# A change to a kernel

A Trainium2 kernel in Tile. Each change is traced through the code before it is run; then its result is given, and at the end why.

## The inputs

From the reference program:

~~~python
kernel_name = 'mk_recurrent_d2_jaxref_r4_4890a3'
~~~

The reference program's inputs, by name, type and shape:

~~~text
L0_attn_x: float32 [4, 1024, 512]
L0_attn_Wqkv: float32 [512, 1536]
L0_attn_bqkv: float32 [1536]
L0_attn_Wout: float32 [512, 512]
L0_attn_bout: float32 [512]
L0_attn_slopes: float32 [16]
L0_ffn_w_fc: float32 [2048, 512]
L0_ffn_w_proj: float32 [512, 2048]
L1_attn_wq: float32 [512, 512]
L1_attn_wk: float32 [512, 512]
L1_attn_wv: float32 [512, 512]
L1_attn_wo: float32 [512, 512]
L1_ffn_wq_gate: int32 [1408, 512]
L1_ffn_s_gate: float32 [1408]
L1_ffn_wq_up: int32 [1408, 512]
L1_ffn_s_up: float32 [1408]
L1_ffn_wq_down: int32 [512, 1408]
L1_ffn_s_down: float32 [512]
~~~

## The kernel

This version passes the check below. Parts that the changes do not touch are left out, as marked.

~~~python
import math
from collections import deque
from contextlib import ExitStack
import numpy as np
import concourse.bass as bass
import concourse.tile as tile
from concourse import mybir
from concourse.masks import make_identity
from concourse._compat import with_exitstack
F32 = mybir.dt.float32
F32R = mybir.dt.float32r
I32 = mybir.dt.int32
AF = mybir.ActivationFunctionType
ALU = mybir.AluOpType
AX = mybir.AxisListType
P = 128
B, N, D = 4, 1024, 512
NT = B * N
H, HD = 16, 32
KD = D // P
NTILE = NT // P
BLK = 512
TPB = BLK // P
NBLK = NT // BLK
# ... lines 25 to 27 left out
QEPS = 1e-6
@with_exitstack
def kernel_body(ctx, tc, ins, out):
    nc = tc.nc
    PSUM = bass.MemoryType.PSUM
    const = ctx.enter_context(tc.tile_pool(name="const", bufs=1))
    dram = ctx.enter_context(tc.tile_pool(name="dram", bufs=1, space=bass.MemoryType.DRAM))
# ... lines 35 to 37 left out
    def big(name):
        return psum.tile([P, 2, 512], F32, tag="big", name=name)
    def acc(name):
        return psum.tile([P, 512], F32, tag="acc", name=name)
    def tr(name):
        return psum.tile([P, 4, P], F32, tag="tr", name=name)
    x1 = dram.tile([NT, D], F32, tag="x1", name="x1")
    x1_t = x1.rearrange("(t p) d -> t p d", p=P)
    s0 = dram.tile([NT, D], F32, tag="s0", name="s0")
    s0_t = s0.rearrange("(t p) d -> t p d", p=P)
    ident = const.tile([P, P], F32, tag="ident", name="ident")
    make_identity(nc, ident)
    ones = const.tile([P, P], F32, tag="ones", name="ones")
    nc.vector.memset(ones, 1.0)
    eps5 = const.tile([P, 1], F32, tag="eps5", name="eps5")
    nc.vector.memset(eps5, 1e-5)
    eps6 = const.tile([P, 1], F32, tag="eps6", name="eps6")
    nc.vector.memset(eps6, 1e-6)
    onesr = const.tile([P, P], F32R, tag="onesr", name="onesr")
    nc.vector.tensor_copy(onesr, ones)
    xpool = ctx.enter_context(tc.tile_pool(name="xn", bufs=2, reuse_waits="tile"))
    def xpair(name):
        return [xpool.tile([P, KD, BLK], F32, tag=f"xp{n}", name=f"{name}_{n}") for n in range(2)]
    es1 = ExitStack()
    w0 = es1.enter_context(tc.tile_pool(name="w0", bufs=1, reuse_waits="tile"))
    shared = ("wk", "wq", "wv", "wo")
    def shared_tile(tag, name):
        return w0.tile([P, KD, D], F32, tag=tag, name=name)
    layer0 = ctx.enter_context(ExitStack())
    st0 = [const.tile([P, TPB, 4], F32, tag=f"st0_{i}", name=f"st0_{i}") for i in range(NBLK)]
    st1 = const.tile([P, NTILE, 2], F32, tag="st1", name="st1")
    shift = const.tile([P, NTILE], F32, tag="shift", name="shift")
    one_i = const.tile([P, TPB], I32, tag="one_i", name="one_i")
    nc.vector.memset(one_i, 1)
    xnT_d = [dram.tile([KD, P, N], F32, tag=f"xnT{b}", name=f"xnT_d{b}") for b in range(B)]
    xp0_d = [
        [dram.tile([KD, P, BLK], F32, tag=f"xp0_{i}_{m}", name=f"xp0_d{i}_{m}") for m in range(2)]
        for i in range(NBLK)
    ]
    more_d = dram.tile([NBLK, BLK], F32, tag="more", name="more_d")
    def moments(pool, src, dst, name, pinned=False):
        n = src.shape[1] // 512
        bs = pool.tile([P, n, 6], F32, tag=f"bs{n}", name=f"bs_{name}")
        for c in range(n):
            seen = nc.vector.bn_stats(bs[:, c, :], src[:, c * 512 : (c + 1) * 512])
            if pinned:
                tc.keep_in_program_order(seen)
        nc.vector.bn_aggr(dst, bs.rearrange("p c s -> p (c s)"))
    def inv_std(v, eps):
        nc.scalar.activation(v, v, AF.Sqrt, bias=eps)
        nc.vector.reciprocal(v, v)
    def root(v, eps, pool, name, pinned=False):
        n = v.shape[1]
        w = pool.tile([P, 3, n], F32, tag="rw", name=f"rw_{name}")
        bits = pool.tile([P, n], I32, tag="rb", name=f"rb_{name}")
        first = nc.vector.tensor_scalar(w[:, 0, :], v, eps, None, ALU.add)
        if pinned:
            tc.keep_in_program_order(first)
        nc.vector.tensor_tensor(bits, w[:, 0, :].bitcast(I32), one_i, ALU.logical_shift_right)
        nc.vector.tensor_scalar(bits, bits, -1.0, 1597463007.0, ALU.mult, ALU.add)
        nc.vector.tensor_scalar(w[:, 0, :], w[:, 0, :], -0.5, None, ALU.mult)
        y = bits.bitcast(F32)
        for it in range(3):
            nc.vector.tensor_tensor(w[:, 1, :], y, y, ALU.mult)
            nc.vector.tensor_tensor(w[:, 1, :], w[:, 1, :], w[:, 0, :], ALU.mult)
            to = v if it == 2 else w[:, 2, :]
            nc.vector.scalar_tensor_tensor(to, w[:, 1, :], 1.5, y, ALU.add, ALU.mult)
            y = to
    def norm1(blk, pool):
        ts = slice(blk * TPB, (blk + 1) * TPB)
        root(st1[:, ts, 1], 1e-5, pool, f"n{blk}", True)
        nc.vector.scalar_tensor_tensor(
            shift[:, ts], st1[:, ts, 0], -1.0, st1[:, ts, 1], ALU.mult, ALU.mult
        )
    def transpose_to(dst, src, name, on_scalar):
        t = tr(f"tr_{name}")
        for k in range(4):
            nc.tensor.transpose(t[:, k, :], src[:, k * P : (k + 1) * P], ident)
        if on_scalar:
            nc.scalar.copy(dst, t)
        else:
            nc.vector.tensor_copy(dst, t)
    NH0 = FF0 // P
    f0w = layer0.enter_context(tc.tile_pool(name="f0w", bufs=1, reuse_waits="tile"))
    f0s = layer0.enter_context(tc.tile_pool(name="f0s", bufs=2, reuse_waits="tile"))
# ... lines 123 to 127 left out
    wpj = [f0w.tile([P, D], F32R, tag=f"wpj{c}", name=f"wpj{c}") for c in range(wpj0)]
# ... lines 129 to 135 left out
    gam = {n: f0w.tile([P, 4], F32, tag=f"gam_{n}", name=f"gam_{n}") for n in chunks}
    part0 = {n: f0w.tile([P, NH0], F32, tag=f"part_{n}", name=f"part_{n}") for n in chunks}
    def raw0(n, c, use):
        w = f0s.tile([P, D], F32, tag="raw", name=f"raw_{n}{c}_{use}")
        tc.keep_in_program_order(nc.sync.dma_start(out=w, in_=chunks[n][c]))
        return w
    def magnitude(n, c, w):
        tc.keep_in_program_order(
            nc.vector.tensor_reduce(
                part0[n][:, c : c + 1], w, AX.X, ALU.add, apply_absolute_value=True
            )
        )
    def thresholds(n):
        tot = tr(f"tot_{n}")[:, 0, :]
        nc.tensor.matmul(tot[:, :NH0], lhsT=ones, rhs=part0[n], start=True, stop=True)
        g = gam[n]
        nc.vector.tensor_reduce(g[:, 0:1], tot[:, :NH0], AX.X, ALU.add)
        nc.vector.tensor_scalar(g[:, 0:1], g[:, 0:1], 1.0 / (FF0 * D), None, ALU.mult)
        nc.vector.tensor_scalar(g[:, 1:2], g[:, 0:1], QEPS, 0.5, ALU.add, ALU.mult)
        nc.vector.tensor_scalar(g[:, 2:3], g[:, 1:2], -1.0, None, ALU.mult)
        nc.vector.tensor_scalar(g[:, 3:4], g[:, 0:1], 0.5, None, ALU.mult)
    def ternary(n, c, w):
        if n == "fc":
            k, j = divmod(c, FF0 // D)
            dst = wfc[k][:, j * D : (j + 1) * D]
        else:
            dst = wpj[c]
        neg = f0s.tile([P, D], F32, tag="neg", name=f"neg_{n}{c}", bufs=1)
        tc.keep_in_program_order(
            nc.vector.tensor_scalar(neg, w, gam[n][:, 2:3], None, ALU.is_lt)
        )
        nc.vector.scalar_tensor_tensor(dst, w, gam[n][:, 1:2], neg, ALU.is_gt, ALU.subtract)
    def weights0():
        jobs = [(magnitude, n, c) for n in chunks for c in range(NH0)]
        jobs += [(ternary, "fc", c) for c in range(NH0)] + [(ternary, "pj", c) for c in range(wpj0)]
        w = raw0(*jobs[0][1:], 0)
        for m, (job, n, c) in enumerate(jobs):
            nxt = raw0(*jobs[m + 1][1:], m + 1) if m + 1 < len(jobs) else None
            if m == 2 * NH0:
                for each in chunks:
                    thresholds(each)
            job(n, c, w)
            w = nxt
            yield
    xparts = {}
    def ffn_in(blk):
        xparts[blk] = xpair(f"xp_{blk}")
        for m in range(2):
            tc.keep_in_program_order(
                nc.sync.dma_start(out=xparts[blk][m], in_=xp0_d[blk][m].rearrange("k p n -> p k n"))
            )
    with ExitStack() as es:
        psum = es.enter_context(
            tc.tile_pool(name="psum0", bufs=2, space=PSUM, reuse_waits="tile")
        )
        wp = es.enter_context(tc.tile_pool(name="a0w", bufs=1, reuse_waits="tile"))
        p2 = es.enter_context(tc.tile_pool(name="a0", bufs=2, reuse_waits="tile"))
        xt = {}
        def load_x(blk):
            for i in range(TPB):
                t = blk * TPB + i
                xt[t] = p2.tile([P, D], F32, tag="x", name=f"x0_{t}", bufs=4)
                nc.sync.dma_start(out=xt[t], in_=x_t[t])
# ... lines 199 to 202 left out
        held = [w.rearrange("p k n -> p (k n)") for j in range(2) for w in xpair(f"wqkv{j}")]
        wqkv = [w[:, : 3 * D] for w in held]
        bqk = wp.tile([P, 8], F32, tag="bqk", name="bqk")
# ... lines 206 to 213 left out
        slb = wp.tile([P, H], F32, tag="slb", name="slb")
        nc.sync.dma_start(out=slb, in_=ins["slopes"].partition_broadcast(P))
        slp = wp.tile([P, 4], F32, tag="slp", name="slp")
        nc.sync.dma_start(out=slp, in_=ins["slopes_p"])
        bdmask = wp.tile([P, P], F32, tag="bdmask", name="bdmask")
        nc.sync.dma_start(out=bdmask, in_=ins["c_bdmask"])
        kj = wp.tile([P, 1], F32, tag="kj", name="kj")
# ... lines 221 to 223 left out
        wout = wp.tile([P, KD, D], F32, tag="wout", name="wout")
        nc.sync.dma_start(out=wout, in_=ins["Wout"].rearrange("(k p) n -> p k n", p=P))
        dec = wp.tile([P, H, P], F32, tag="dec", name="dec")
        qdec = held[0][:, 3 * D :].rearrange("p (g i) -> p g i", i=P)
        kdec = wp.tile([P, H], F32, tag="kdec", name="kdec")
        blkdec = wp.tile([P, 4], F32, tag="blkdec", name="blkdec")
        state = [wp.tile([P, TPB + 1, P], F32, tag=f"st{g}", name=f"state{g}") for g in range(4)]
        xnTs, vs, oTs = {}, {}, {}
        mores = {}
        def moments0(blk):
            st = st0[blk]
            for i in range(TPB):
                t = blk * TPB + i
                moments(p2, xt[t], st[:, i, 0:2], f"a{t}", True)
            nc.vector.tensor_copy(st[:, :, 2], st[:, :, 1])
            inv_std(st[:, :, 1], eps5)
            xnTs[blk] = p2.tile([P, KD, BLK], F32, tag="xnT", name=f"xnT0_{blk}")
            norms0(blk)
        def norms0(blk):
            st = st0[blk]
            nc.vector.tensor_tensor(st[:, :, 3], st[:, :, 1], st[:, :, 1], ALU.mult)
            nc.vector.tensor_tensor(st[:, :, 3], st[:, :, 3], st[:, :, 2], ALU.mult)
            inv_std(st[:, :, 3], eps6)
            nc.gpsimd.dma_start(out=more_d[blk].rearrange("(i p) -> p i", p=P), in_=st[:, :, 3])
        def scale(blk):
            more = mores[blk] = p2.tile([P, BLK], F32, tag="s", name=f"more_{blk}")
            tc.keep_in_program_order(
                nc.sync.dma_start(out=more, in_=more_d[blk].partition_broadcast(P))
            )
            for k in range(KD):
                x = xnTs[blk][:, k, :]
                tc.keep_in_program_order(nc.gpsimd.tensor_tensor(x, x, more, ALU.mult))
        def split(blk, k):
            x = xnTs[blk][:, k, :]
            hi = p2.tile([P, BLK], F32, tag="xn", name=f"hi_{blk}_{k}")
            tc.keep_in_program_order(nc.scalar.copy(hi.bitcast(F32R), x))
            tc.keep_in_program_order(
                nc.vector.tensor_tensor(x.bitcast(F32R), x, hi, ALU.subtract)
            )
            for m, part in enumerate((hi, x)):
                tc.keep_in_program_order(nc.gpsimd.dma_start(out=xp0_d[blk][m][k], in_=part))
        def turn0(blk, i):
            st = st0[blk]
            t = blk * TPB + i
            xn = p2.tile([P, D], F32, tag="xn", name=f"xn0_{t}")
            nc.vector.tensor_scalar(
                xn, xt.pop(t), st[:, i, 0:1], st[:, i, 1:2], ALU.subtract, ALU.mult
            )
            transpose_to(xnTs[blk][:, :, i * P : (i + 1) * P], xn, f"x0_{t}", True)
        def values(blk, i):
            if i == 0:
                vs[blk] = p2.tile([P, TPB, D], F32, tag="v", name=f"v0_{blk}")
            a = acc(f"v0ps_{blk}_{i}")
            for k in range(KD):
                nc.tensor.matmul(
                    a, lhsT=xnTs[blk][:, k, i * P : (i + 1) * P], rhs=wqkv[k][:, 2 * D : 3 * D],
                    start=(k == 0), stop=(k == KD - 1),
                )
            nc.vector.tensor_tensor(vs[blk][:, i, :], a, vb, ALU.add)
        def output(blk, i):
            a = acc(f"wo0_{blk}_{i}")
            for g in range(4):
                nc.tensor.matmul(
                    a, lhsT=oTs[blk, g][:, i * P : (i + 1) * P], rhs=wout[:, g, :],
                    start=(g == 0), stop=(g == 3),
                )
            s = p2.tile([P, D], F32, tag="s", name=f"s0_{blk}_{i}")
            nc.vector.tensor_tensor(s, a, boutb, ALU.add)
            nc.sync.dma_start(out=s0_t[blk * TPB + i], in_=s)
        def project(blk, g):
            nm = f"{blk}_{g}"
            qT = p2.tile([P, BLK], F32, tag="qT", name=f"qT0_{nm}")
            kT = p2.tile([P, BLK], F32, tag="kT", name=f"kT0_{nm}")
# ... lines 297 to 306 left out
            qd = p2.tile([P, TPB, P], F32, tag="qd", name=f"qd0_{nm}")
# ... lines 308 to 312 left out
        def used(blk):
            return TPB if blk % 2 == 0 else TPB - 1
        def turn_k(blk, g, kT):
# ... lines 316 to 320 left out
            kd = p2.tile([P, TPB, P], F32, tag="kd", name=f"kd0_{nm}", bufs=1)
# ... lines 322 to 351 left out
        def scores(blk, g, qT, kT):
# ... lines 353 to 363 left out
            for pair in range(2):
                pt = p2.tile([P, 2, TPB, P], F32, tag="pt", name=f"pt0_{nm}_{pair}", bufs=3)
# ... lines 366 to 373 left out
        def outs(blk, g, qd, pts):
# ... lines 375 to 392 left out
            oTs[blk, g] = p2.tile([P, BLK], F32, tag="oT", name=f"oT0_{nm}", bufs=6)
# ... lines 394 to 396 left out
        xnTs[0] = p2.tile([P, KD, BLK], F32, tag="xnT", name="xnT0_0")
        for i in range(TPB + 1):
            if i < TPB:
                bs = p2.tile([P, 1, 6], F32, tag="bs1", name=f"bs_a{i}")
# ... lines 401 to 412 left out
        with tc.tile_pool(name="decw", bufs=1) as dp:
            cst = dp.tile([P, 3, P], F32, tag="cst", name="cst")
# ... lines 415 to 470 left out
    with ExitStack() as es:
        pp = es.enter_context(
            tc.tile_pool(name="psumf0", bufs=1, space=PSUM, reuse_waits="tile")
        )
        p2 = es.enter_context(tc.tile_pool(name="f0", bufs=2, reuse_waits="tile"))
        def tr0(name):
            return pp.tile([P, KD, P], F32, tag="tr", name=name)
        hparts, sums, mvs, x1s, xnTp = {}, {}, {}, {}, {}
        for c in range(wpj0, NH0):
            wpj.append(p2.tile([P, D], F32R, tag=f"wpj{c}", name=f"wpj{c}", bufs=1))
        rows = p2.tile([P, D], F32, tag="rows", name="rows", bufs=1)
        before = None
        def hidden(blk, c):
            nonlocal before
            xp = xparts[blk]
            a = pp.tile([P, BLK], F32, tag="fc", name=f"fc_{blk}_{c}", bufs=2)
# ... lines 487 to 492 left out
            h = p2.tile([P, BLK], F32, tag="h", name=f"h_{blk}_{c}", bufs=3)
            nc.scalar.activation(h, a, AF.Gelu, scale=gam["fc"][:, 0:1])
            hp = [
                p2.tile([P, BLK], F32R, tag=f"hp{n}", name=f"hp{n}_{blk}_{c}", bufs=10)
# ... lines 497 to 499 left out
            sq = p2.tile([P, BLK], F32, tag="sq", name=f"sq_{blk}_{c}")
            nc.scalar.activation(sq, h, AF.Square)
            nc.vector.tensor_tensor(hp[1], h, hp[0].bitcast(F32), ALU.subtract)
            if c == 0:
                sums[blk] = p2.tile([P, 2, BLK], F32, tag="sums", name=f"sums_{blk}")
# ... lines 505 to 513 left out
        def stats(blk):
# ... lines 515 to 522 left out
            mv = mvs[blk] = p2.tile([P, 4, TPB], F32, tag="mv", name=f"mv_{blk}")
# ... lines 524 to 532 left out
        def proj(blk, i, c):
            t = blk * TPB + i
            if c == 0:
                ds[i] = pp.tile([P, D], F32, tag="pj", name=f"pj_{t}", bufs=5)
            for n in range(2):
                nc.tensor.matmul(
                    ds[i], lhsT=hparts[blk, c][n][:, i * P : (i + 1) * P], rhs=wpj[c],
                    start=(c == 0 and n == 0), stop=(c == NH0 - 1 and n == 1),
                )
        def gate(blk, i):
# ... lines 543 to 545 left out
            x = p2.tile([P, D], F32, tag="xl" if last else "xr", name=f"x0r_{t}")
            nc.sync.dma_start(out=x, in_=x_t[t])
            s = p2.tile([P, D], F32, tag="sl" if last else "s", name=f"s0_{t}")
            nc.sync.dma_start(out=s, in_=s0_t[t])
            sc = mv[:, 3, i : i + 1]
            y = p2.tile([P, D], F32, tag="y", name=f"y0_{t}")
            nc.vector.scalar_tensor_tensor(y, rows, mv[:, 0, i : i + 1], ds.pop(i), ALU.mult, ALU.add)
            th = x1s[t] = p2.tile([P, D], F32, tag="th", name=f"th0_{t}", bufs=5)
# ... lines 554 to 560 left out
        def turn_out(blk, i):
            t = blk * TPB + i
            if i == 0:
                xnTp[blk] = p2.tile([P, KD, BLK], F32, tag="xnTp", name=f"xnTp_{blk}", bufs=1)
            xn = p2.tile([P, D], F32, tag="xn", name=f"xn1_{t}")
            nc.scalar.activation(
                xn, x1s.pop(t), AF.Identity, bias=shift[:, t : t + 1], scale=st1[:, t, 1:2]
            )
            tp = tr0(f"tr_x1_{t}")
            for k in range(KD):
                nc.tensor.transpose(tp[:, k, :], xn[:, k * P : (k + 1) * P], ident)
            nc.scalar.copy(xnTp[blk][:, :, i * P : (i + 1) * P], tp)
            if i == TPB - 1:
                b, h = divmod(blk, 2)
                nc.sync.dma_start(
                    out=xnT_d[b].rearrange("k p n -> p k n")[:, :, h * BLK : (h + 1) * BLK],
                    in_=xnTp.pop(blk),
                )
        es.enter_context(tc.manual_schedule(engines={mybir.EngineType.PE}))
        W = {}
        for g in range(NH0 * NBLK + 2 + 2 * TPB):
            blk, c = divmod(g, NH0)
            if g == NH0 * NBLK:
                for n in ("wk", "wq", "wv"):
                    W[n] = shared_tile(n, n)
                    tc.keep_in_program_order(
                        nc.gpsimd.dma_start(
                            out=W[n], in_=ins[n + "T"].rearrange("(k p) n -> p k n", p=P)
                        )
                    )
            if blk < NBLK:
                if c == 1 and blk + 1 < NBLK:
                    ffn_in(blk + 1)
                hidden(blk, c)
                if blk == 0 and wpj0 + c < NH0:
                    ternary("pj", wpj0 + c, raw0("pj", wpj0 + c, "f"))
            for i in range(TPB):
                q = g - 2 - 2 * i
                if 0 <= q < NH0 * NBLK:
                    proj(q // NH0, i, q % NH0)
            if c == 0 and blk == 1:
                rps = tr0("rows_ps").rearrange("p k c -> p (k c)")
                for w in range(NH0):
                    nc.tensor.matmul(
                        rps, lhsT=onesr, rhs=wpj[w], start=(w == 0), stop=(w == NH0 - 1)
                    )
                nc.scalar.copy(rows, rps)
            if blk and c == 1:
                stats(blk - 1)
            if blk and c % 2 and c < 2 * TPB:
                gate(blk - 1, c // 2)
            if blk and c == 12:
                norm1(blk - 1, p2)
            if 0 < blk < NBLK and c >= 14:
                turn_out(blk - 1, c - 14)
            if blk >= 2 and c in (0, 2):
                turn_out(blk - 2, 2 + c // 2)
    layer0.close()
    s1 = dram.tile([NT, D], F32, tag="s1", name="s1")
    s1_t = s1.rearrange("(t p) d -> t p d", p=P)
    sg, su, sg2, sgu = [
        const.tile([P, NH1], F32, tag=n, name=n) for n in ("sg", "su", "sg2", "sgu")
# ... lines 623 to 627 left out
    w1 = es1.enter_context(tc.tile_pool(name="a1w", bufs=1, reuse_waits="tile"))
    needed = []
# ... lines 630 to 635 left out
    def weight(stage, pool, pinned=False):
# ... lines 637 to 639 left out
        if n == "down":
            src = ins["wq_downT"][c * P : (c + 1) * P, :].rearrange("p (k n) -> p k n", n=P)
        else:
            src = ins[f"wq_{n}T"][:, c * P : (c + 1) * P].rearrange("(k p) n -> p k n", p=P)
        load = nc.sync.dma_start(out=q, in_=src)
        j = m // 4
        if j not in fours:
            tag = quads[j] if j < len(quads) else f"wf{j}"
            fours[j] = pool.tile([P, KD, D], F32, tag=tag, name=f"wf{j}")
        w = ws[n, c] = fours[j][:, m % 4, :].bitcast(F32R).rearrange("p (k n) -> p k n", n=P)
        if pinned:
            tc.keep_in_program_order(load)
        def less():
            op = nc.vector.tensor_scalar(w, q, -128.0, None, ALU.add)
            if pinned:
                tc.keep_in_program_order(op)
        return less
    def parts1(blk, stage, pinned=False):
        b, h = divmod(blk, 2)
        xp = [a.bitcast(F32R) for a in xpair(f"xp1_{blk}")]
        for k in range(KD):
            xs = stage(f"xs_{blk}_{k}")
            each = [
                nc.sync.dma_start(out=xs, in_=xnT_d[b][k, :, h * BLK : (h + 1) * BLK]),
                nc.scalar.copy(xp[0][:, k, :], xs),
                nc.vector.tensor_tensor(
                    xp[1][:, k, :], xs, xp[0][:, k, :].bitcast(F32), ALU.subtract
                ),
            ]
            if pinned:
                for op in each:
                    tc.keep_in_program_order(op)
        return xp
    with ExitStack() as es:
        wp = es.enter_context(tc.tile_pool(name="a1c", bufs=1, reuse_waits="tile"))
        p2 = es.enter_context(tc.tile_pool(name="a1", bufs=2, reuse_waits="tile"))
        def ring(name):
            return pp.tile([P, 2, 512], F32, tag="ring", name=name, bufs=3)
        def acc1(name):
            return pp.tile([P, 512], F32, tag="acc1", name=name)
        TB = N // P
        QKS = 1.0 / math.sqrt(HD)
        xnTs, heads = {}, {}
        def load1(b):
            xnTs[b] = xpair(f"xnT1_{b}")
            for h in range(2):
                load = nc.sync.dma_start(
                    out=xnTs[b][h],
                    in_=xnT_d[b].rearrange("k p n -> p k n")[:, :, h * BLK : (h + 1) * BLK],
                )
                if b:
                    tc.keep_in_program_order(load)
        load1(0)
        cs = w1.tile([P, 2, N], F32, tag="cs", name="cs")
        nc.sync.dma_start(out=cs, in_=ins["c_rope"])
        twice = []
        second = wp.tile([P, 1], F32, tag="second", name="second")
        nc.sync.dma_start(out=second, in_=ins["c_second"])
        partner = []
        for i in range(2):
            m2 = wp.tile([P, TPB, P], F32, tag=f"m2_{i}", name=f"m2_{i}")
            nc.gpsimd.memset(m2, 0.0)
            twice.append(m2)
            rr = wp.tile([P, 512], F32, tag=f"rr_{i}", name=f"rr_{i}")
            nc.gpsimd.memset(rr, 0.0)
            partner.append(rr)
        def cols4(out, lhsT, rhs, start, stop):
            for r0 in range(0, P, HD):
                nc.tensor.matmul(
                    out[r0 : r0 + HD, :], lhsT=lhsT[:, r0 : r0 + HD], rhs=rhs,
                    start=start, stop=stop,
                )
        def late(i):
            t = NTILE - TPB + i
            x = p2.tile([P, D], F32, tag="x", name=f"x1_{t}", bufs=1)
            tc.keep_in_program_order(nc.sync.dma_start(out=x, in_=x1_t[t]))
            xn = p2.tile([P, D], F32, tag="xn", name=f"xn1_{t}", bufs=1)
            tc.keep_in_program_order(
                nc.scalar.activation(
                    xn, x, AF.Identity, bias=shift[:, t : t + 1], scale=st1[:, t, 1:2]
                )
            )
            return xn
        def late_turn(i, xn):
            cols = slice((TB - TPB + i) * P, (TB - TPB + i + 1) * P)
            tp = acc1(f"tr_x1_l{i}").rearrange("p (k c) -> p k c", c=P)
            for k in range(KD):
                nc.tensor.transpose(tp[:, k, :], xn[:, k * P : (k + 1) * P], ident)
            xt = p2.tile([P, KD, P], F32, tag="xt", name=f"xt_l{i}", bufs=1)
            nc.scalar.copy(xt, tp)
            nc.sync.dma_start(out=xnT_d[B - 1].rearrange("k p n -> p k n")[:, :, cols], in_=xt)
        def heads_in(b, g, bank):
            nm = f"{b}_{g}"
            v = p2.tile([P, TB, P], F32, tag="v", name=f"v1_{nm}", bufs=3)
            kT = p2.tile([P, N], F32, tag="wkT", name=f"wkT1_{nm}", bufs=3)
            qT = p2.tile([P, N], F32, tag="wqT", name=f"wqT1_{nm}", bufs=3)
            heads[b, g] = v, kT, qT
            def turned(n, dst, half):
                xnT = xnTs[b][half]
                a = bank(f"{n}1_{nm}_{half}")
                for k in range(KD):
                    for j in range(2):
                        part = slice(j * 256, (j + 1) * 256)
                        cols4(
                            a[:, part], W[n][:, k, g * P : (g + 1) * P], xnT[:, k, part], k == 0 and j == 0, k == KD - 1 and j == 1,
                        )
                        if k < KD - 1 or j == 0:
                            yield
                cols = slice(half * 512, (half + 1) * 512)
                raw = p2.tile([P, 512], F32, tag="raw", name=f"raw_{n}_{nm}_{half}")
                nc.scalar.copy(raw, a)
                rr = partner[half]
                for r0 in range(0, P, HD):
                    for d0, s0 in ((r0, r0 + HD // 4), (r0 + HD // 4, r0)):
                        nc.sync.dma_start(
                            out=rr[d0 : d0 + HD // 4, :], in_=raw[s0 : s0 + HD // 4, :]
                        )
                nc.vector.tensor_tensor(dst[:, cols], a, cs[:, 0, cols], ALU.mult)
                nc.gpsimd.tensor_tensor(rr, rr, cs[:, 1, cols], ALU.mult)
                nc.gpsimd.tensor_tensor(dst[:, cols], dst[:, cols], rr, ALU.add)
                yield
            def straight(half):
                xnT = xnTs[b][half]
                a = bank(f"v1ps_{nm}_{half}")
                for i in range(TPB):
                    for k in range(KD):
# ... lines 766 to 768 left out
                        )
                        if k % 2 and (k < KD - 1 or i < TPB - 1):
                            yield
                nc.scalar.copy(
                    v[:, half * TPB : (half + 1) * TPB, :], a.rearrange("p (c e) -> p c e", e=P)
                )
                yield
            return [turned(n, dst, half) for n, dst in (("wk", kT), ("wq", qT)) for half in range(2)] + [
                straight(half) for half in range(2)
            ]
        def total(z, part, kb, n):
            for h in range(4):
                nc.tensor.matmul(
                    z[h * HD : (h + 1) * HD, :], lhsT=ones[:, :HD], rhs=part[:, h, :],
                    start=(kb == 0), stop=(kb == n - 1),
                )
        def divide(u, yr, z):
            b, g, qh = u
            zs = p2.tile([P, 512], F32, tag="zs", name=f"zs_{b}_{g}_{qh}", bufs=1)
            nc.scalar.copy(zs, z)
            yT = p2.tile([P, 512], F32, tag=f"yT{qh}", name=f"yT_{b}_{g}_{qh}", bufs=5 + qh)
            for c in range(TPB):
                cols = slice(c * P, (c + 1) * P)
                nc.vector.reciprocal(zs[:, cols], zs[:, cols])
            nc.gpsimd.tensor_tensor(yT, yr, zs, ALU.mult)
            yTs[b][g, qh] = yT
        def wo_out(b, qh, yT, bank):
            def chain(i):
                a = bank(f"wo1_{b}_{i}")
                c0 = (i % TPB) * P
                for g in range(4):
                    for j in range(2):
                        cols = slice(j * 256, (j + 1) * 256)
                        cols4(
                            a[:, cols], yT[g, qh][:, c0 : c0 + P], W["wo"][:, g, cols],
                            g == 0 and j == 0, g == 3 and j == 1,
                        )
                        if g < 3 or j == 0:
                            yield
                so = p2.tile([P, D], F32, tag="so", name=f"so_{b}_{i}")
                nc.scalar.copy(so, a)
                nc.sync.dma_start(out=s1_t[b * TB + i], in_=so)
                yield
            return [chain(i) for i in range(qh * TPB, (qh + 1) * TPB)]
        spots = 0
        def spread(name):
            nonlocal spots
            spots += 1
            return ring(name)[:, 0, :] if spots % 2 else acc1(name)
        def advance(parts):
            nonlocal chain
            for _ in range(parts):
                if chain is not None:
                    next(chain)
        def top(u, j, pair, mx):
            b, g, qh = units[u]
            _, kT, qT = heads[b, g]
            qt, n = j // 2, j % 2
            sq = ring(f"sq_{u}_{j}_{pair}")
            q0 = qh * 512 + qt * P
            for hh in range(2):
                r = slice((2 * pair + hh) * HD, (2 * pair + hh + 1) * HD)
                nc.tensor.matmul(
                    sq[:, hh, :], lhsT=qT[r, q0 : q0 + P],
                    rhs=kT[r, n * 512 : (n + 1) * 512], start=True, stop=True,
                )
            nc.vector.tensor_reduce(mx[:, qt, 2 * pair : 2 * pair + 2, n], sq, AX.X, ALU.max)
        def turn_max(u):
            tp = ring(f"tr_m_{u}")[:, 0, :] if u == nu - 1 else acc1(f"tr_m_{u}")
            for i in range(TPB):
                nc.tensor.transpose(tp[:, i * P : (i + 1) * P], twice[u % 2][:, i, :], ident)
            mf = p2.tile([P, 512], F32, tag="mf", name=f"mf_{u}", bufs=1)
            nc.scalar.copy(mf, tp)
            mh = p2.tile([P, 512], F32R, tag="mh", name=f"mh_{u}", bufs=1)
            nc.scalar.copy(mh, mf)
            mTs[u] = p2.tile([P, 512], F32R, tag="mT", name=f"mT_{u}")
            nc.vector.scalar_tensor_tensor(
                mTs[u], mh.bitcast(F32), second, mf, ALU.mult, ALU.add
            )
        def expo(u, kb, pT):
            b, g, qh = units[u]
            _, kT, qT = heads[b, g]
            sks = [ring(f"sk_{u}_{kb}_{pair}") for pair in range(2)]
            for h in range(4):
                r = slice(h * HD, (h + 1) * HD)
                nc.tensor.matmul(
                    sks[h // 2][:, h % 2, :], lhsT=kT[r, kb * P : (kb + 1) * P],
                    rhs=qT[r, qh * 512 : (qh + 1) * 512], start=True, stop=False,
                )
            for h in range(4):
                r = slice(h * HD, h * HD + 2)
                nc.tensor.matmul(
                    sks[h // 2][:, h % 2, :], lhsT=onesr[r, :], rhs=mTs[u][r, :],
                    start=False, stop=True,
                )
            for pair in range(2):
                nc.scalar.activation(
                    pT[:, 2 * pair : 2 * pair + 2, :], sks[pair], AF.Exp, scale=QKS
                )
        def weigh(u, kb, pT, y):
            v = heads[units[u][0], units[u][1]][0]
            for h in range(4):
                r = slice(h * HD, (h + 1) * HD)
                nc.tensor.matmul(
                    y[r, :], lhsT=v[:, kb, r], rhs=pT[:, h, :],
                    start=(kb == 0), stop=(kb == TB - 1),
                )
        loaded = None
        def exps(e):
            if not 0 <= e < TB * nu:
                return
            u, kb = divmod(e, TB)
            pT = pTs[e] = p2.tile([P, 4, 512], F32, tag="pT", name=f"pT_{e}", bufs=3)
            expo(u, kb, pT)
            if u == nu - 2:
                return
            k0 = TB // 2 if u == nu - 1 else 0
            add = nc.vector if e + LAG >= TB * nu else nc.gpsimd
            if kb == k0 + 1:
                parts[u] = p2.tile([P, 4, 512], F32, tag="part", name=f"part_{u}")
                add.tensor_tensor(parts[u], pTs[e - 1], pT, ALU.add)
            elif kb > k0:
                add.tensor_tensor(parts[u], parts[u], pT, ALU.add)
        def raw1(name):
            return p2.tile([P, 512], F32, tag="raw", name=name)
        es.enter_context(tc.manual_schedule(engines={mybir.EngineType.PE}))
        units = [(b, g, qh) for b in range(B) for g in range(4) for qh in range(2)]
        nu, LAG = len(units), TB + 2
        yTs = {b: {} for b in range(B)}
        chain = None
        with tc.tile_pool(name="psumst", bufs=1, space=PSUM, reuse_waits="tile") as ps:
            banks = [ps.tile([P, 512], F32, tag=f"b{i}", name=f"first_{i}") for i in range(8)]
            firsts = [banks[i] for i in (0, 1, 5, 7, 4, 3)]
            for m, c in enumerate(heads_in(0, 0, lambda name: firsts.pop(0))):
                chain = c
                advance(8)
                if m == 3:
                    norm1(NBLK - 1, p2)
        pp = es.enter_context(
            tc.tile_pool(name="psuma", bufs=1, space=PSUM, reuse_waits="tile")
        )
        must, spare = deque(), deque()
        mx, mTs, pTs, ys, parts, lates, soon = {}, {}, {}, {}, {}, {}, {}
        for s in range(TB * nu + LAG + 1):
            e = s - LAG
            if s % (2 * TB) == 0 and s < TB * nu:
                assert not must
                n = s // (2 * TB) + 1
                if n < 4 * B:
                    b, g = divmod(n, 4)
                    must.extend(heads_in(b, g, acc1))
                    if g == 3 and b + 1 < B:
                        load1(b + 1)
                left = 2
            if s in soon and s < TB * nu:
                spare.extend(wo_out(*soon.pop(s), acc1))
            if s % 2 == 0:
                chain = None
                if spare and left and s < TB * nu:
                    chain = spare.popleft()
                    left -= 1
                elif must:
                    chain = must.popleft()
            if s == 2 * TB:
                W["wo"] = shared_tile("wo", "wo")
                tc.keep_in_program_order(
                    nc.sync.dma_start(
                        out=W["wo"], in_=ins["woT"].rearrange("(k p) n -> p k n", p=P)
                    )
                )
            if s % 4 == 0 and s // 4 < TPB:
                lates[s + 2] = s // 4, late(s // 4)
            if s < TB * nu:
                u, j = divmod(s, TB)
                if j == 0:
                    mx[u] = p2.tile([P, TPB, 4, 2], F32, tag="mx", name=f"mx_{u}")
                for pair in range(2):
                    top(u, j, pair, mx[u])
                if j == TB - 1:
                    m2 = twice[u % 2].rearrange("p q (h c) -> p q h c", c=HD)
                    for c in range(2):
                        nc.vector.tensor_reduce(m2[:, :, :, c], mx[u], AX.X, ALU.max, negate=True)
                    del mx[u]
            late_exp = s >= TB * nu
            if late_exp:
                exps(e)
            if 1 <= e <= TB * nu:
                u, kb = divmod(e - 1, TB)
                if kb == 0:
                    ys[u] = pp.tile([P, 512], F32, tag="y", name=f"y_{u}")
                weigh(u, kb, pTs[e - 1], ys[u])
                if u >= nu - 2:
                    if kb == 0:
                        z_last = acc1(f"z_{u}")
                    if u < nu - 1 or kb < TB // 2:
                        total(z_last, pTs[e - 1], kb, TB)
                pTs.pop(e - 2, None)
                if kb == TB - 1:
                    yr = p2.tile([P, 512], F32, tag="yr", name=f"yr_{u}", bufs=1)
                    nc.scalar.copy(yr, ys[u])
                    ys[u] = yr
                    if u == nu - 2:
                        divide(units[u], ys.pop(u), z_last)
                        soon[s] = units[u][0], units[u][2], yTs[B - 1]
            held = 0
            zu = (s - 4) // TB - 2
            if s % TB == 0 and 0 < s <= TB * nu:
                turn_max(s // TB - 1)
            elif s % TB == 4 and 0 <= zu < nu - 2:
                z = ring(f"z_{zu}")[:, 0, :] if zu == nu - 3 else acc1(f"z_{zu}")
                total(z, parts.pop(zu), 0, 1)
                divide(units[zu], ys.pop(zu), z)
                b, g, qh = units[zu]
                if g == 3:
                    soon[s + 4] = b, qh, yTs[b]
            elif s in lates:
                late_turn(*lates.pop(s))
            else:
                held = 1
                advance(1)
            if not late_exp:
                exps(e)
            advance(4 - held)
            if TB * nu - 12 <= s < TB * nu:
                nxt = weight(raw1, w0, True)
                if loaded:
                    loaded()
                loaded = nxt
                if s == TB * nu - 1:
                    loaded()
        soon = [*soon.values()]
        for new in soon:
            spare.extend(wo_out(*new, lambda name: ring(name)[:, 0, :]))
        for m, chain in enumerate(spare):
            advance(8)
            if m == 1:
                total(z_last, parts.pop(nu - 1), TB - 1, TB)
                divide(units[-1], ys.pop(nu - 1), z_last)
        xp1 = parts1(0, raw1, True)
        for chain in wo_out(*units[-1][::2], yTs[B - 1], spread):
            advance(8)
    def ffn1_slots():
        pp = es1.enter_context(
            tc.tile_pool(name="psumf1", bufs=1, space=PSUM, reuse_waits="tile")
        )
        wp = es1.enter_context(tc.tile_pool(name="f1w", bufs=1, reuse_waits="tile"))
        p2 = es1.enter_context(tc.tile_pool(name="f1", bufs=2, reuse_waits="tile"))
        es1.enter_context(tc.manual_schedule(engines={mybir.EngineType.PE}))
        def stage(name):
            return p2.tile([P, 512], F32, tag="stage", name=name, bufs=6)
        xp = xp1
        while len(ws) < len(needed):
            weight(stage, w0 if len(ws) < 4 * len(quads) else wp)()
        sdb = wp.tile([P, D], F32, tag="sdb", name="sdb")
        nc.sync.dma_start(out=sdb, in_=ins["s_down"].partition_broadcast(P))
        hparts, ds = {}, {}
        def gated(blk, c, xp):
            gu = []
            for n in ("gate", "up"):
                a = pp.tile([P, BLK], F32, tag="gu", name=f"{n}_{blk}_{c}", bufs=3)
                for k in range(KD):
                    for m in range(2):
                        nc.tensor.matmul(
                            a, lhsT=ws[n, c][:, k, :], rhs=xp[m][:, k, :],
                            start=(k == 0 and m == 0), stop=(k == KD - 1 and m == 1),
                        )
                gu.append(a)
            h = p2.tile([P, BLK], F32, tag="h", name=f"h1_{blk}_{c}", bufs=3)
            nc.scalar.activation(h, gu[0], AF.Tanh, scale=sg2[:, c : c + 1])
            nc.vector.scalar_tensor_tensor(h, h, 1.0, gu[0], ALU.add, ALU.mult)
            nc.vector.scalar_tensor_tensor(h, h, sgu[:, c : c + 1], gu[1], ALU.mult, ALU.mult)
            hp = [
                p2.tile([P, BLK], F32R, tag=f"hp{n}", name=f"hp1{n}_{blk}_{c}", bufs=10)
                for n in range(2)
            ]
            nc.scalar.copy(hp[0], h)
            nc.vector.tensor_tensor(hp[1], h, hp[0].bitcast(F32), ALU.subtract)
            hparts[blk, c] = hp
        def down(blk, i, c):
            if c == 0:
                ds[i] = pp.tile([P, D], F32, tag="dn", name=f"dn_{blk}_{i}", bufs=5)
            w = ws["down", c].rearrange("p k n -> p (k n)")
            for n in range(2):
                nc.tensor.matmul(
                    ds[i], lhsT=hparts[blk, c][n][:, i * P : (i + 1) * P], rhs=w,
                    start=(c == 0 and n == 0), stop=(c == NH1 - 1 and n == 1),
                )
        def gate(blk, i):
            t = blk * TPB + i
            s = p2.tile([P, D], F32, tag="s", name=f"s1_{t}", bufs=4)
            nc.sync.dma_start(out=s, in_=s1_t[t])
            x = p2.tile([P, D], F32, tag="x", name=f"x2_{t}", bufs=4)
            nc.sync.dma_start(out=x, in_=x1_t[t])
            z = p2.tile([P, D], F32, tag="z", name=f"z1_{t}", bufs=4)
            th = p2.tile([P, D], F32, tag="th", name=f"th1_{t}", bufs=4)
# ... lines 1064 to 1074 left out
        most = const.tile([P, len(order)], F32, tag="most", name="most")
        for g in range(NH1 * NBLK + 2 + 2 * TPB):
# ... lines 1077 to 1097 left out
            if m == len(order):
                over = const.tile([P, 1], F32, tag="over", name="over")
                nc.vector.tensor_reduce(over, most, AX.X, ALU.max)
            if m == len(order) + 2:
                tot = pp.tile([P, BLK], F32, tag="gu", name="tr_over", bufs=3)[0:1, :P]
                nc.tensor.transpose(tot, over, ident)
                top = const.tile([1, 1], F32, tag="top", name="top")
                nc.vector.tensor_reduce(top, tot, AX.X, ALU.max)
                nc.vector.tensor_scalar(top, top, 4095.5, None, ALU.is_gt)
                again = const.tile([1, 1], I32, tag="again", name="again")
                nc.vector.tensor_copy(again, top)
        return again
    def ffn1_whole():
        nonlocal psum
        psum = es1.enter_context(
            tc.tile_pool(name="psum1w", bufs=2, space=PSUM, reuse_waits="tile")
        )
        wp = es1.enter_context(tc.tile_pool(name="f1ww", bufs=1, reuse_waits="tile"))
        p2 = es1.enter_context(tc.tile_pool(name="f1wp", bufs=2, reuse_waits="tile"))
        sg = wp.tile([P, NH1], F32, tag="sg", name="sgw")
        nc.sync.dma_start(out=sg, in_=ins["s_gate"])
        su = wp.tile([P, NH1], F32, tag="su", name="suw")
        nc.sync.dma_start(out=su, in_=ins["s_up"])
        sdb = wp.tile([P, D], F32, tag="sdb", name="sdbw")
        nc.sync.dma_start(out=sdb, in_=ins["s_down"].partition_broadcast(P))
        sg2 = wp.tile([P, NH1], F32, tag="sg2", name="sg2w")
        nc.vector.tensor_scalar(sg2, sg, 0.5, None, ALU.mult)
        sgu = wp.tile([P, NH1], F32, tag="sgu", name="sguw")
        nc.vector.tensor_tensor(sgu, sg2, su, ALU.mult)
        wg, wu, wd = [], [], []
        def weight(n, c, src, lst):
            q = p2.tile([P, KD, P], I32, tag="wint", name=f"{n}_int{c}w", bufs=4)
            nc.sync.dma_start(out=q, in_=src)
            w = wp.tile([P, KD, P], F32, tag=f"w{n}{c}", name=f"w{n}{c}w")
            nc.vector.tensor_scalar(w, q, -128.0, None, ALU.add)
            lst.append(w)
# ... lines 1134 to 1142 left out
        def prep2(blk):
            for i in range(TPB):
                t = blk * TPB + i
                x2[t] = p2.tile([P, D], F32, tag="x", name=f"x2_{t}w", bufs=8)
                nc.sync.dma_start(out=x2[t], in_=x1_t[t])
            xnT = p2.tile([P, KD, BLK], F32, tag="xnT", name=f"xnT2_{blk}w")
            for i in range(TPB):
                t = blk * TPB + i
                xn = p2.tile([P, D], F32, tag="xn", name=f"xn2_{t}w")
                nc.gpsimd.tensor_scalar(
                    xn, x2[t], st1[:, t, 0:1], st1[:, t, 1:2], ALU.subtract, ALU.mult
                )
                tp = tr(f"tr_x2_{t}w")
                for k in range(KD):
                    nc.tensor.transpose(tp[:, k, :], xn[:, k * P : (k + 1) * P], ident)
                nc.scalar.copy(xnT[:, :, i * P : (i + 1) * P], tp)
            return xnT
        def gated(blk, xnT):
            hs = []
            for c in range(NH1):
# ... lines 1163 to 1169 left out
                h = p2.tile([P, BLK], F32, tag="h", name=f"h1_{blk}_{c}w", bufs=13)
                nc.scalar.activation(h, gu[:, 0, :], AF.Tanh, scale=sg2[:, c : c + 1])
                nc.vector.scalar_tensor_tensor(h, h, 1.0, gu[:, 0, :], ALU.add, ALU.mult)
                nc.vector.scalar_tensor_tensor(
                    h, h, sgu[:, c : c + 1], gu[:, 1, :], ALU.mult, ALU.mult
                )
                hs.append(h)
            return hs
        def down(blk, hs):
            for i in range(TPB):
                t = blk * TPB + i
                s = p2.tile([P, D], F32, tag="s", name=f"s1_{t}w")
# ... lines 1182 to 1188 left out
                z = p2.tile([P, D], F32, tag="z", name=f"z1_{t}w")
                nc.vector.tensor_tensor(z, d, sdb, ALU.mult)
                th = p2.tile([P, D], F32, tag="th", name=f"th1_{t}w")
                nc.scalar.activation(th, z, AF.Tanh, scale=0.5)
                nc.vector.scalar_tensor_tensor(th, th, 1.0, z, ALU.add, ALU.mult)
                nc.vector.scalar_tensor_tensor(th, th, 0.5, s, ALU.mult, ALU.mult)
                nc.gpsimd.tensor_tensor(th, th, x2.pop(t), ALU.add)
                nc.sync.dma_start(out=out_t[t], in_=th)
        xnT = prep2(0)
# ... lines 1198 to 1208 left out
def _constants():
    f32 = np.float32
    j = np.arange(P)
    diff = j[None, :] - j[:, None]
    decay = np.stack([np.maximum(diff, 0), diff >= 0, np.broadcast_to(j, (P, P))], 1).astype(f32)
    bdmask = (j[:, None] // HD == j[None, :] // HD).astype(f32)
    kj = (P - j).astype(f32)[:, None]
    half, quarter = HD // 2, HD // 4
    inv = (f32(1.0) / f32(10000.0) ** (np.arange(0, HD, 2, dtype=f32) / f32(HD))).astype(f32)
    ang = np.arange(N, dtype=f32)[:, None] * inv[None, :]
    rope = np.zeros((P, 2, N), f32)
    for f in range(P):
        i = f % HD
        if i >= half:
            rope[f, 0] = 1.0
            continue
        low = i < quarter
        rope[f, 0] = np.cos(ang[:, i])
        rope[f, 1] = -np.sin(ang[:, i]) if low else np.sin(ang[:, i])
    second = -(j % HD == 1).astype(f32)[:, None]
    return {"c_decay": decay, "c_bdmask": bdmask, "c_kj": kj, "c_second": second, "c_rope": rope}
def kernel(
    L0_attn_x, L0_attn_Wqkv, L0_attn_bqkv, L0_attn_Wout, L0_attn_bout, L0_attn_slopes,
    L0_ffn_w_fc, L0_ffn_w_proj, L1_attn_wq, L1_attn_wk, L1_attn_wv, L1_attn_wo,
    L1_ffn_wq_gate, L1_ffn_s_gate, L1_ffn_wq_up, L1_ffn_s_up, L1_ffn_wq_down, L1_ffn_s_down,
):
    import concourse.bacc as bacc
    from concourse.bass_utils import run_bass_kernel_spmd
    a = np.asarray
    bqkv = a(L0_attn_bqkv)
    given = {
        "x": a(L0_attn_x).reshape(NT, D),
        "Wqkv": a(L0_attn_Wqkv),
        "bqk": bqkv[: 2 * D].reshape(8, P).T,
        "bv": bqkv[2 * D :],
        "Wout": a(L0_attn_Wout),
        "bout": a(L0_attn_bout),
        "slopes": a(L0_attn_slopes),
        "slopes_p": np.repeat(a(L0_attn_slopes), HD).reshape(4, P).T,
        "w_fcT": a(L0_ffn_w_fc).T,
        "w_projT": a(L0_ffn_w_proj).T,
        "wqT": a(L1_attn_wq).T,
        "wkT": a(L1_attn_wk).T,
        "wvT": a(L1_attn_wv).T,
        "woT": a(L1_attn_wo).T,
        "wq_gateT": a(L1_ffn_wq_gate).T,
        "wq_upT": a(L1_ffn_wq_up).T,
        "wq_downT": a(L1_ffn_wq_down).T,
        "s_gate": a(L1_ffn_s_gate).reshape(NH1, P).T,
        "s_up": a(L1_ffn_s_up).reshape(NH1, P).T,
        "s_down": a(L1_ffn_s_down),
        **_constants(),
    }
    nc = bacc.Bacc("TRN2", target_bir_lowering=False, num_devices=1)
    arrays, ins = {}, {}
    for name, v in given.items():
        v = np.ascontiguousarray(v)
        arrays[f"in_{name}"] = v
        ins[name] = nc.dram_tensor(
            f"in_{name}", v.shape, mybir.dt.from_np(v.dtype), kind="ExternalInput"
        ).ap()
    out = nc.dram_tensor("out", (NT, D), F32, kind="ExternalOutput").ap()
    with tile.TileContext(nc) as tc:
        kernel_body(tc, ins, out)
    r = run_bass_kernel_spmd(nc, [arrays], core_ids=[0])
    return r.results[0]["out"].reshape(B, N, D)
~~~

## The check

Each version is built for the chip and then run in the instruction-level simulator with its race detector on. The run must end, and the outputs must be finite and agree with the reference within bounds. A version can fail by a data race, a semaphore race, a deadlock, NaN or inf, wrong values, a read of memory that it has not written, or a refusal by the build. The simulator fills memory that was never written with NaN and refuses most reads of bytes that still belong to an earlier tile. Tile gives a tile its slot at its first write; tiles of one tag take their slots in the order in which the code first writes them, while other ready work may be reordered; a deadlock over slots is found when the kernel is built. The race detector takes semaphore waits and drains, with what follows from them, as order. Queue order serves between TensorE's matmuls and transposes, except in the row-tile case below; on another engine it does not order a compute instruction's write after an earlier compute instruction's read, whatever the distance. It also counts as data races, when nothing orders them, two engines on one PSUM bank and 32-partition quadrant, reads included; two matmuls from different row tiles of one tiling mode into one bank and quadrant; and two Pool instructions in which different Q7 cores both read or both write the same 16 partitions, the cores being counted from each operand's start partition. A wait on an engine's compute instruction covers its earlier compute instructions. Most reads of SBUF or PSUM bytes last written under another tensor's name are refused, padding included.

## Change 1, to the kernel above

~~~diff
--- before.py
+++ after.py
@@ -53,6 +53,8 @@
     nc.vector.memset(eps5, 1e-5)
     eps6 = const.tile([P, 1], F32, tag="eps6", name="eps6")
     nc.vector.memset(eps6, 1e-6)
+    less128 = const.tile([P, 1], F32, tag="less128", name="less128")
+    nc.vector.memset(less128, -128.0)
     onesr = const.tile([P, P], F32R, tag="onesr", name="onesr")
     nc.vector.tensor_copy(onesr, ones)
     xpool = ctx.enter_context(tc.tile_pool(name="xn", bufs=2, reuse_waits="tile"))
@@ -650,9 +652,12 @@
         if pinned:
             tc.keep_in_program_order(load)
         def less():
-            op = nc.vector.tensor_scalar(w, q, -128.0, None, ALU.add)
             if pinned:
-                tc.keep_in_program_order(op)
+                tc.keep_in_program_order(
+                    nc.scalar.activation(w, q, AF.Identity, bias=less128)
+                )
+            else:
+                nc.vector.tensor_scalar(w, q, -128.0, None, ALU.add)
         return less
     def parts1(blk, stage, pinned=False):
         b, h = divmod(blk, 2)
@@ -693,8 +698,6 @@
         cs = w1.tile([P, 2, N], F32, tag="cs", name="cs")
         nc.sync.dma_start(out=cs, in_=ins["c_rope"])
         twice = []
-        second = wp.tile([P, 1], F32, tag="second", name="second")
-        nc.sync.dma_start(out=second, in_=ins["c_second"])
         partner = []
         for i in range(2):
             m2 = wp.tile([P, TPB, P], F32, tag=f"m2_{i}", name=f"m2_{i}")
@@ -837,14 +840,8 @@
             tp = ring(f"tr_m_{u}")[:, 0, :] if u == nu - 1 else acc1(f"tr_m_{u}")
             for i in range(TPB):
                 nc.tensor.transpose(tp[:, i * P : (i + 1) * P], twice[u % 2][:, i, :], ident)
-            mf = p2.tile([P, 512], F32, tag="mf", name=f"mf_{u}", bufs=1)
-            nc.scalar.copy(mf, tp)
-            mh = p2.tile([P, 512], F32R, tag="mh", name=f"mh_{u}", bufs=1)
-            nc.scalar.copy(mh, mf)
             mTs[u] = p2.tile([P, 512], F32R, tag="mT", name=f"mT_{u}")
-            nc.vector.scalar_tensor_tensor(
-                mTs[u], mh.bitcast(F32), second, mf, ALU.mult, ALU.add
-            )
+            nc.scalar.copy(mTs[u], tp)
         def expo(u, kb, pT):
             b, g, qh = units[u]
             _, kT, qT = heads[b, g]
@@ -946,9 +943,12 @@
                     top(u, j, pair, mx[u])
                 if j == TB - 1:
                     m2 = twice[u % 2].rearrange("p q (h c) -> p q h c", c=HD)
-                    for c in range(2):
-                        nc.vector.tensor_reduce(m2[:, :, :, c], mx[u], AX.X, ALU.max, negate=True)
-                    del mx[u]
+                    m1 = p2.tile([P, TPB, 4], F32, tag="m1", name=f"m1_{u}")
+                    nc.vector.tensor_reduce(m1, mx.pop(u), AX.X, ALU.max, negate=True)
+                    nc.scalar.copy(m2[:, :, :, 0].bitcast(F32R), m1)
+                    nc.gpsimd.tensor_tensor(
+                        m2[:, :, :, 1], m1, m2[:, :, :, 0], ALU.subtract
+                    )
             late_exp = s >= TB * nu
             if late_exp:
                 exps(e)
@@ -972,7 +972,7 @@
                         soon[s] = units[u][0], units[u][2], yTs[B - 1]
             held = 0
             zu = (s - 4) // TB - 2
-            if s % TB == 0 and 0 < s <= TB * nu:
+            if s % TB == 1 and TB < s <= TB * nu + 1:
                 turn_max(s // TB - 1)
             elif s % TB == 4 and 0 <= zu < nu - 2:
                 z = ring(f"z_{zu}")[:, 0, :] if zu == nu - 3 else acc1(f"z_{zu}")
@@ -1225,8 +1225,7 @@
         low = i < quarter
         rope[f, 0] = np.cos(ang[:, i])
         rope[f, 1] = -np.sin(ang[:, i]) if low else np.sin(ang[:, i])
-    second = -(j % HD == 1).astype(f32)[:, None]
-    return {"c_decay": decay, "c_bdmask": bdmask, "c_kj": kj, "c_second": second, "c_rope": rope}
+    return {"c_decay": decay, "c_bdmask": bdmask, "c_kj": kj, "c_rope": rope}
 def kernel(
     L0_attn_x, L0_attn_Wqkv, L0_attn_bqkv, L0_attn_Wout, L0_attn_bout, L0_attn_slopes,
     L0_ffn_w_fc, L0_ffn_w_proj, L1_attn_wq, L1_attn_wk, L1_attn_wv, L1_attn_wo,
~~~

### Trace

1. The hunks, in order.
 - Constants: `less128`, a [P, 1] F32 tile in `const`, is set to -128.0 by VectorE.
 - `weight.less`: the pinned form becomes a ScalarE Identity activation with `bias=less128`; the unpinned form stays on VectorE.
 - Attention setup: `second` and its load go.
 - `turn_max`: `mf`, `mh` and the VectorE combination go; `mTs[u]` (F32R, tag `mT`) is now copied straight from PSUM `tp`.
 - Main loop, `j == TB - 1`: two reduces into `m2` become one reduce into `m1` (new tag in `p2`), a ScalarE copy into column 0 as F32R, and a GpSimd subtract into column 1.
 - Main loop dispatch: `turn_max` moves from `s % TB == 0` to `s % TB == 1`. PSUM tag touched: `acc1` (`ring` for the last unit).
 - `_constants`: `c_second` goes.

2. `less128`. Its memset precedes every use in program order and Tile tracks the tile. The input `q` is an int32 stage tile or bitcast; the output `w` is an F32R view. The Trainium skill gives ACTIVATE as `func(scale * in + bias)` in fp32, with the bias a per-partition operand. Integers up to 255 less 128 are exact. The definition of `q` is left out (lines 637 to 639), but the old VectorE op read the same `q` as a number. The next load into the `raw` slot waits on this reader through the tile's release. Nothing wrong here.

3. Removal of `second`. Its only reader was the removed `scalar_tensor_tensor` in `turn_max`. `_constants` feeds `given` through `**_constants()`, so the `ins` entry vanishes along with its only user. No dangling name is printed.

4. `m1` and `m2`. `mx[u]` is [P, 4, 4, 2]; reducing along X gives [P, 4, 4], the shape of `m1`. `mx.pop(u)` replaces the `del`. Column 0 becomes the rounded -max; column 1 becomes `m1 - m2[..., 0]`, the remainder. GpSimd touches SBUF only. Does the transpose read unwritten columns? `nc.gpsimd.memset(m2, 0.0)` fills the other 30 of each 32. Values: `expo` multiplies rows h*32 and h*32+1 of `mTs` by ones, so hi + lo is added, and the F32R copy leaves an already rounded hi alone. Previously both rows held the whole -max and row 1 had the rounded value subtracted, which is the same sum. The arithmetic agrees.

5. Is `mTs[u]` ready for `expo`? TB = 8, nu = 4*4*2 = 32, LAG = 10. Unit u's first `expo` is at e = 8u, so s = 8u + 10. `turn_max(u)` is at s = 8(u + 1) + 1 = 8u + 9. First: s = 9 against 10. Middle, u = 15: 129 against 130. Last, u = 31: s = 257, allowed by `s <= TB * nu + 1`, against 258. It is one step earlier each time. `twice[u % 2]` is rewritten at s = 8(u + 2) + 7, well after its read.

6. Does the new branch displace another? `lates` keys are 2, 6, 10, 14; the z branch needs s % 8 == 4. Neither is 1 modulo 8. At s % 8 == 0 the `else` now runs `advance(1)` then `advance(3)`; at s % 8 == 1 `turn_max` runs, then `advance(4)`. Each chain still receives four parts on its even step and four on its odd step, eight in all, so no chain is left unfinished.

7. How many `acc1` slots are there? `pp` is opened with `bufs=1`, and `acc1` passes no `bufs`. `ring` has bufs=3 of 4 KiB, six banks; `acc1` one bank; `y` one bank; that is eight, the whole of PSUM. So `acc1` has exactly one slot. Chains from `heads_in(b, g, acc1)` and `wo_out(..., acc1)` use that same slot.

8. Who holds `acc1` at s = 9? At s = 0, n = 1 and `must.extend(heads_in(b, g, acc1))` adds six chains: four `turned` and two `straight`. `spare` is empty then. Even steps 0, 2, 4, 6, 8 take chains one to five. The chain taken at s = 8 is `straight(0)`:
 - its first `next` runs `a = bank(f"v1ps_{nm}_{half}")` and its first matmuls;
 - it yields at each odd k except the final one, seven times, and once more after `nc.scalar.copy(...)`, eight parts in all.
 At s = 8 it gets `advance(1)` and `advance(3)`: four parts, half its matmuls. Its bank has been written and not finished.

9. At s = 9, before any further `advance`, `turn_max(0)` runs. u = 0 is not nu - 1 = 31, so `tp = acc1("tr_m_0")`. The four `nc.tensor.transpose(tp[...])` are its first write and need the single `acc1` slot. That slot is freed only after all accessors of the `v1ps` tile: the remaining matmuls and the ScalarE copy. Those come from the `advance(4)` after `turn_max` in the same step, so they follow the transposes in code order.

10. Could TensorE run the remaining chain matmuls first? The loop runs under `es.enter_context(tc.manual_schedule(engines={mybir.EngineType.PE}))`, entered before the loop, which takes PE order from the program. The transposes then stand ahead of the matmuls that would release their slot, and each waits on the other. Had the scheduler been free on PE, the chain could have been finished first; with the order fixed, it cannot.

11. Did the earlier position avoid this? At s = 8 `turn_max` ran before the new chain's first `next`, and the chain from s = 6 had received its eighth part at s = 7. The z branch (s % 8 == 4) and `late_turn` (2, 6, 10, 14) are likewise on even steps, before the first `advance`. Every other `acc1` user falls between two chains; only the moved one falls inside. Old order: chain complete, transposes, next chain. New order: half a chain, transposes, other half.

12. Is s = 9 an isolated case? At s = 16 a new batch of `must` starts, so s = 17 meets another half-finished chain. The final call at s = 257 uses `ring` and has no such conflict. The cycle at s = 9 is enough.

13. Weighing. The arithmetic, operands and `mTs` timing hold up. The `acc1` conflict does not depend on a schedule: one slot, a half-built tile, and a PE order that puts the new tile's first write ahead of the old tile's last. `heads_in` is partly left out, but its printed yields already place the chain mid-way at s = 9. The forecast is a slot deadlock found when the kernel is built, ahead of any run.

Verdict before the run: it deadlocks (chance of passing: 4 in 100).

### Result

The version deadlocked.

~~~text
DeadlockException: Deadlock detected!
Tile tr_m_0_9507 (needed by I-9508, InstMatmult from kernel.py::842) is waiting for a slot of tag 'acc1' of pool 'psuma' (bufs=1); all of that tag's slots are held by v1ps_0_1_0_9466.
If the tiles on a line above must be live at the same time, raise bufs= for their tag or give some of them another tag.
  line 1270, in kernel: with tile.TileContext(nc) as tc:
~~~

## Trying a fix

Steps 7 to 10 found it: `tr_m_0` (line 842) is turned at s = 9, while `v1ps_0_1_0`, half built at s = 8, holds the one slot of `acc1`. A repair can give the moved transposes a slot that no half-built chain holds; `ring` has three.

~~~diff
--- before.py
+++ after.py
@@ -838,5 +838,5 @@
             nc.vector.tensor_reduce(mx[:, qt, 2 * pair : 2 * pair + 2, n], sq, AX.X, ALU.max)
         def turn_max(u):
-            tp = ring(f"tr_m_{u}")[:, 0, :] if u == nu - 1 else acc1(f"tr_m_{u}")
+            tp = ring(f"tr_m_{u}")[:, 0, :]
             for i in range(TPB):
                 nc.tensor.transpose(tp[:, i * P : (i + 1) * P], twice[u % 2][:, i, :], ident)
~~~

Every `ring` tile written before `turn_max` already has its VectorE or ScalarE readers, none behind a later matmul, so its slot comes free. Chains keep `acc1`, and PSUM stays at eight banks. `expo` still follows one step later, s = 9 against 10. The added `ring` tile shifts the rotation of the three slots. The remaining risk is a fault that the build never reached, such as the pinned ScalarE conversion near s = 244 or the rounding of `m2`. Chance of passing: 84 in 100.

The patched version passed the check.

The run bears the cause out: with `tr_m_` on `ring` at every unit the build finds no cycle and the check passes, though the patched version was not run on a chip. It cures the fault. `acc1` leaves `turn_max` altogether; in return its transposes take turns with the `sq_` and `sk_` tiles and `z_29` for three slots. Neither the pinned conversion nor the `m2` arithmetic was tested alone. No other place to mend shows.

## Why change 1 failed

A tile's first write waits until the slot's previous tile has had its last reader. The message shows the slot wait, and `manual_schedule` in the code fixes the PE order, so a matmul issued later cannot release the slot. Before the change `turn_max` ran on an even step ahead of the new chain's first `next`, when the chain before it already had all eight parts.

On a chip. The build stops while the instructions are being ordered, so no program exists and nothing reaches a chip.

The trace in hindsight. Steps 7 to 11 decide the case and hold. Step 12's conflict at s = 17 was never reached in the failing build, and step 10's case of a free scheduler was not run. Step 2's description of `q` rests on left-out lines of `weight`. The pass of the patched version bears out step 13's view that the arithmetic and the timing of `mTs` hold up, and it shows no second fault behind the first.

To carry over. When a call that takes a tile from a single-slot tag is moved to another loop step under a fixed PE order, count how many parts of the generator sharing that tag have run by then. The call must fall where the holder's last use on PE is already issued, find another slot of the tag free, or take its tile from a tag whose slots no half-run generator holds.
